# A change to a kernel

A Trainium2 kernel in raw Bass. Each change is traced through the code before it is run; then its result is given, and at the end why.

## The inputs

The reference program's inputs, by name, type and shape:

~~~text
x: float32 [32, 112, 256]
ctx_768: float32 [32, 375, 192]
L0_xattn_Wq: float32 [256, 1024]
L0_xattn_Wkv: float32 [192, 2048]
L0_xattn_Wproj: float32 [1024, 256]
L0_xattn_bproj: float32 [256]
L0_ffn_gate_w: float32 [256, 8]
L0_ffn_gate_up_w: float32 [8, 256, 1024]
L0_ffn_down_w: float32 [8, 512, 256]
~~~

## The kernel

This version passes the check below. Parts that the changes do not touch are left out, as marked.

~~~python
from contextlib import ExitStack
import numpy as np
import concourse.bass as bass
from concourse import mybir
from concourse.alu_op_type import AluOpType as ALU
F32 = mybir.dt.float32
F32R = mybir.dt.float32r
BF16 = mybir.dt.bfloat16
I32 = mybir.dt.int32
U32 = mybir.dt.uint32
ACT = mybir.ActivationFunctionType
AX = mybir.AxisListType
B, LQ, C = 32, 112, 256
LKV, CTX = 375, 192
H, DK = 16, 64
HD = H * DK
P = 128
NP = B // 2
KT, KR = 3, LKV // 3
LKE = LKV + 1
NJ = HD // P
HB = H // 2
CT = CTX - P
EPS = 1e-5
SCALE = DK ** -0.5
E, FF = 8, 512
TOK = B * LQ
CAP = TOK // P * P
assert CAP == TOK
STRIDE = CAP + P
NT = (2 * TOK + E * (P - 1)) // P
assert NT % 4 == 3
IDLE = NT - 2 * TOK // P
FJ = FF // P
def ahead(odd, step):
    out = []
    if step == 0 and odd:
        out += [("xT", 0), ("xT", 1)]
    if step % 2 == 1:
        out.append(("K", step // 2))
        if odd:
            out.append(("q", step // 2))
    if step in (2, 4, 6):
        out.append(("V", (1, step // 2 - 1)))
    if step in (10, 12, 14):
        out.append(("V", (0, step // 2 - 5)))
    if step == 8:
        out += [("yT", 0), ("yT", 1)]
    return [(odd, step, kind, a) for kind, a in out]
PAIR = [it for odd in (0, 1) for s in range(H) for it in ahead(odd, s)]
START = [(1, -1, "yT", 0), (1, -1, "yT", 1)] + [
    it for s in range(H) for it in ahead(1, s) if not (it[2] == "V" and it[3][0] == 1)]
LAST = [it for it in PAIR if it[2] not in ("q", "xT", "yT") and not (it[0] and it[2] == "K")
        and not (it[0] and it[2] == "V" and it[3][0] == 0)]
def n_split(items):
    return sum(it[2] != "V" for it in items)
class Ahead:
    def __init__(self, i):
        self.items = START if i is None else LAST if isinstance(i, int) and i == NP - 1 else PAIR
        k = 0 if i is None else i
        base = 0 if i is None else 1
        self.first = i is None
        self.n0 = base * len(START) + k * len(PAIR)
        self.split0 = base * n_split(START) + k * n_split(PAIR)
        self.v0 = base * (len(START) - n_split(START)) + k * (len(PAIR) - n_split(PAIR))
        self.bank0 = base * len(START) % 2
    def at(self, odd, step):
        return [k for k, it in enumerate(self.items) if it[0] == odd and it[1] == step]
    def find(self, odd, kind, a):
        return [k for k, it in enumerate(self.items) if (it[0], it[2], it[3]) == (odd, kind, a)][0]
    def bank(self, k):
        return (self.bank0 + k) % 2
    def made(self, k):
        return self.n0 + k + 1
    def split(self, k):
        return self.split0 + n_split(self.items[:k + 1])
    def values(self, k):
        return self.v0 + k + 1 - n_split(self.items[:k + 1])
    def split_in_pair_before(self, odd, kind, a):
        k = [n for n, it in enumerate(PAIR) if (it[0], it[2], it[3]) == (odd, kind, a)][0]
        return self.split0 - n_split(PAIR[k + 1:])
    def values_in_pair_before(self, odd, kind, a):
        k = [n for n, it in enumerate(PAIR) if (it[0], it[2], it[3]) == (odd, kind, a)][0]
        return self.v0 - (len(PAIR[k + 1:]) - n_split(PAIR[k + 1:]))
def known(v):
    return isinstance(v, int)
def there(v, end):
    return not known(v) or 0 <= v < end
def over_pairs(eng, body, first=1, end=NP - 1, tail=True):
    for i in range(first):
        body(i)
    with eng.Fori(first, end) as i:
        body(i)
    for i in range(end, NP):
        body(i)
    if tail:
        body(NP)
def over_tiles(body_of, eng):
    body_of(0)
    with eng.Fori(1, NT // 4) as i:
        body_of(i)
    body_of(NT // 4)
def row_at(t, b):
    return t[:, b, :] if known(b) else t[:, bass.ds(b, 1), :].rearrange("p o k -> p (o k)")
def dram_at(t, b):
    return t[b] if known(b) else t[bass.ds(b, 1)].rearrange("o q c -> (o q) c")
def attention_and_experts(nc, x, ctx_in, Wq, Wkv, Wproj, bproj, gate_w, gate_up_w, down_w, out):
    x2_dram = nc.dram_tensor("x2_scratch", [B, LQ, C], F32).ap()
    bins = nc.dram_tensor("bins", [E * STRIDE + IDLE * P, C], F32).ap()
    y_dram = nc.dram_tensor("expert_rows", [NT * P, C], F32).ap()
    with ExitStack() as stack:
        base = (nc.sbuf_base + 63) // 64 * 64
        size = (nc.sbuf_usable_end - base) // 64 * 64 - 64
        stack.enter_context(nc.sbuf_tensor("arena", [P, size // 4], F32))
        place = {"at": base + 64}
        def sb(name, shape, dt):
            bytes_ = int(np.prod(shape[1:])) * (2 if dt == BF16 else 4)
            t = nc.alloc_sbuf_tensor_at(name, shape, dt, offset=place["at"])
            place["at"] += (bytes_ + 31) // 32 * 32
            assert place["at"] <= base + size, name
            return t
        def sem(name):
            return stack.enter_context(nc.semaphore(name))
        ident = sb("ident", [P, P], F32)
        before = sb("before", [LQ, LQ], BF16)
# ... lines 126 to 143 left out
        shared_from = place["at"]
        WqH = sb("WqH", [P, 2, HD], F32R)
        WqL = sb("WqL", [P, 2, HD], F32R)
        WkvH = sb("WkvH", [P, 2 * HD], F32R)
        WkvL = sb("WkvL", [P, 2 * HD], F32R)
        WkvT = sb("WkvT", [P, 2 * HD], F32R)
        WkvU = sb("WkvU", [CT, 2 * HD], F32R)
        WpH = sb("WpH", [P, NJ, C], F32R)
        WpL = sb("WpL", [P, NJ, C], F32R)
        gw = sb("gw", [P, 2, E], F32)
        bias = sb("bias", [LQ, C], F32)
        y_sb = sb("y_sb", [KR, 2, KT, 2 * P], F32)
        yA_h = sb("yA_h", [P, 2, LKE], F32R)
        yA_l = sb("yA_l", [P, 2, LKE], F32R)
        yB = sb("yB", [P, 2, LKE], F32R)
        K_h = sb("K_h", [P, NJ, LKE], F32R)
        K_l = sb("K_l", [P, NJ, LKE], F32R)
        q_h = sb("q_h", [P, NJ, 2 * LQ], F32R)
        q_l = sb("q_l", [P, NJ, 2 * LQ], F32R)
        V = sb("V", [KR, KT, HD], F32)
        prob = sb("prob", [LQ, 2, LKV], F32)
        probT = sb("probT", [KR, 2, KT * LQ], F32)
        neg_max = sb("neg_max", [LQ, 2], F32)
        row_sum = sb("row_sum", [LQ, 2, HB], F32)
        inv_sum = sb("inv_sum", [LQ, HB], F32)
        O_sb = sb("O_sb", [LQ, HD], F32)
        OT_h = sb("OT_h", [P, NJ, LQ], F32R)
        OT_l = sb("OT_l", [P, NJ, LQ], F32R)
        x_sb = sb("x_sb", [LQ, 2, C], F32)
        xn = sb("xn", [LQ, 2, C], F32)
        xT_h = sb("xT_h", [P, 2, 2 * LQ], F32R)
        xT_l = sb("xT_l", [P, 2, 2 * LQ], F32R)
        stat1 = sb("stat1", [LQ, 2, 6], F32)
        mv1 = sb("mv1", [LQ, 2, 2], F32)
        std1 = sb("std1", [LQ, 2, 2], F32)
# ... lines 179 to 232 left out
        first_tile = sb("first_tile", [LQ, 2 * B], F32)
        banks = [stack.enter_context(nc.psum_tensor(f"bank{k}", [P, 512], F32)) for k in range(8)]
        S_ps, PT_ps, A_ps, O_ps, C_ps = banks[0:2], banks[2:4], banks[4:6], banks[6], banks[7]
        gate_ps, up_ps, hT_ps, hidT_ps = banks[0:2], banks[2:4], banks[4], banks[5]
        down_ps = banks[6:8]
        raw_in = [sem(f"raw_in{k}") for k in range(2)]
        small_in = sem("small_in")
        consts = sem("consts")
        passed = sem("passed")
        w_hi, w_lo = sem("w_hi"), sem("w_lo")
        y_in = [sem(f"y_in{k}") for k in range(2)]
        x_in = sem("x_in")
        xres_in = [sem(f"xres_in{k}") for k in range(2)]
        made = sem("made")
        hi_done, lo_done = sem("hi_done"), sem("lo_done")
        v_done = sem("v_done")
        scores_made, max_done, exp_done = sem("scores_made"), sem("max_done"), sem("exp_done")
        probT_made = sem("probT_made")
        probT_even, probT_odd = sem("probT_even"), sem("probT_odd")
        pv_made = sem("pv_made")
        inv_done, O_done = sem("inv_done"), sem("O_done")
        OT_made, OT_hi, OT_lo = sem("OT_made"), sem("OT_hi"), sem("OT_lo")
        proj_made, x2_done, x2_out = sem("proj_made"), sem("x2_done"), [sem("x2_out0"), sem("x2_out1")]
        st1, ag1, eps1, rs1, xn_done = sem("st1"), sem("ag1"), sem("eps1"), sem("rs1"), sem("xn_done")
        xb_done = sem("xb_done")
        st2, ag2, eps2, rs2, hn_done = sem("st2"), sem("ag2"), sem("eps2"), sem("rs2"), sem("hn_done")
        hnT_made, hnT_done = sem("hnT_made"), sem("hnT_done")
        logits_made, top_neg, gates_done = sem("logits_made"), sem("top_neg"), sem("gates_done")
        top_done, topi_done, topf_done = sem("top_done"), sem("topi_done"), sem("topf_done")
        onehot_done, chosen_done = sem("onehot_done"), sem("chosen_done")
        counts_made, binat_done, running_done = sem("counts_made"), sem("binat_done"), sem("running_done")
# ... lines 264 to 266 left out
        scattered = [sem("scattered0"), sem("scattered1")]
# ... lines 268 to 282 left out
        N_CONSTS = 18
        N_PLAN = 18
        block = stack.enter_context(nc.Block())
        @block.sync
        def _(sp):
            def load_y(b, slot):
                rows = ctx_in[b:b + 1] if known(b) else ctx_in[bass.ds(b, 1)]
                rows = rows.rearrange("o (k p) c -> p (o k) c", p=KR)
                sp.dma_start(y_sb[:, slot, :, 0:CTX], rows).then_inc(y_in[slot], 16)
                sp.dma_start(y_sb[:, slot, :, CTX:2 * P], rows[:, :, P:CTX]).then_inc(y_in[slot], 16)
            def load_x(pair):
                rows = x[bass.ds(2 * pair, 2)] if not known(pair) else x[2 * pair:2 * pair + 2]
                sp.dma_start(x_sb[:], rows.rearrange("b q c -> q b c")).then_inc(x_in, 16)
            sp.sem_inc(x2_out[1], 16)
            load_y(0, 0)
# ... lines 298 to 312 left out
            load_x(1)
            sp.wait_ge(made, a.made([k for k, it in enumerate(START) if it[2:] == ("yT", 1)][1]))
            load_y(3, 1)
            sp.wait_ge(consts, 1)
            for k in range(IDLE):
                r = E * STRIDE + k * P
                sp.dma_start(bins[r:r + P, :], zero[:]).then_inc(idle_out, 16)
            def pair(i):
                a = Ahead(i)
                if known(i) and i == NP - 2:
# ... lines 323 to 327 left out
                for odd in (0, 1):
# ... lines 329 to 336 left out
                    if not known(i) or i + 2 < NP:
                        sp.wait_ge(made, a.made(a.find(odd, "yT", 1)))
                        load_y(b + 4, odd)
                    if odd and (not known(i) or i + 2 < NP):
# ... lines 341 to 345 left out
            sp.wait_ge(gates_done, B)
            sp.wait_ge(x2_out[0], 16 * NP)
            sp.wait_ge(x2_out[1], 16 * NP + 16)
            sp.wait_ge(scattered[0], 32 * NP)
            sp.wait_ge(scattered[1], 32 * NP)
            sp.wait_ge(pads_out, 16 * E)
            sp.wait_ge(idle_out, 16 * IDLE)
            def load_rows(t, slot):
                r = sp.value_load(tile_row[0:1, t:t + 1] if known(t) else tile_row[0:1, bass.ds(t, 1)],
                                  min_val=0, max_val=E * STRIDE + (IDLE - 1) * P)
                sp.dma_start(h_in[:, slot, :], bins[bass.ds(r, P), :]).then_inc(h_in_ld[slot], 16)
            def load_x2(b, slot):
                sp.dma_start(g_x[:, slot, :], dram_at(x2_dram, b)).then_inc(gx_in[slot], 16)
# ... lines 359 to 362 left out
            def four_tiles(i):
                for k in range(4):
                    t = 4 * i + k
                    if there(t + 3, NT):
                        if not known(t) or t >= 1:
                            sp.wait_ge(hT_made, t)
                        load_rows(t + 3, (k + 3) % 4)
                    if there(t - 1, NT):
                        sp.wait_ge(y_done, t)
                        rows = y_dram[(t - 1) * P:t * P, :] if known(t) else y_dram[bass.ds(t * P - P, P), :]
                        sp.dma_start(rows, y_out[:, (k + 1) % 2, :]).then_inc(y_store[(k + 1) % 2], 16)
            over_tiles(four_tiles, sp)
            def last_four(i):
                for k in range(4):
                    b = 4 * i + k
                    sp.wait_ge(gout_done, b + 1)
                    sp.dma_start(dram_at(out, b), g_out[:, k, :]).then_inc(out_store[k], 16)
                    if not known(i) or i < B // 4 - 1:
                        load_x2(b + 4, k)
# ... lines 382 to 387 left out
        def _(pool):
# ... lines 389 to 396 left out
            for t in (yA_h, yA_l, yB):
                pool.memset(t[:, :, LKV:LKE].bitcast(F32), 0.0).then_inc(consts, 1)
            pool.iota(iota_e[:], [[1, E]], base=0, channel_multiplier=0,
                      allow_small_or_imprecise_dtypes=True).then_inc(consts, 1)
            pool.iota(iota_tile[:], [[P, CAP // P]], base=0, channel_multiplier=0,
                      allow_small_or_imprecise_dtypes=True).then_inc(consts, 1)
            pool.iota(iota_t[:], [[1, NT]], base=0, channel_multiplier=0,
                      allow_small_or_imprecise_dtypes=True).then_inc(consts, 1)
            pool.iota(iota_p[:], [[STRIDE, E]], base=0, channel_multiplier=1,
                      allow_small_or_imprecise_dtypes=True).then_inc(consts, 1)
            pool.wait_ge(consts, N_CONSTS - 3)
            pool.affine_select(out=ident[:], in_=ident[:], compare_op=ALU.not_equal, fill=1.0, base=0,
# ... lines 409 to 411 left out
            pool.affine_select(out=le_mask[:], in_=le_mask[:], compare_op=ALU.is_ge, fill=0.0, base=0,
                               pattern=[[1, E], [-1, E]], channel_multiplier=0).then_inc(consts, 1)
            def norm_x(pair):
                pool.wait_ge(ag1, 2 * pair + 2)
                pool.sem_inc(passed, 1)
                pool.tensor_scalar(std1[:, :, 0], mv1[:, :, 1], EPS, None, ALU.add).then_inc(eps1, 1)
                pool.wait_ge(eps1, pair + 1)
                pool.tensor_tensor(std1[:, :, 1], std1[:, :, 0], minus_half[:, 0:2], ALU.pow).then_inc(rs1, 1)
                if not known(pair) or pair > 0:
                    a = Ahead(pair - 2 if not known(pair) or pair > 1 else None)
                    pool.wait_ge(made, a.made(a.find(1, "xT", 1)))
                pool.wait_ge(rs1, pair + 1)
                pool.sem_inc(passed, 1)
                for r in range(2):
                    pool.tensor_scalar(xn[:, r, :], x_sb[:, r, :], mv1[:, r, 0:1], std1[:, r, 1:2],
                                       ALU.subtract, ALU.mult).then_inc(xn_done, 1)
            norm_x(0)
            def scatter(b, slot):
                pool.wait_ge(row_done, b + 1)
                pool.sem_inc(passed, 1)
                for k in range(2):
                    pool.indirect_dma_start(bins, bass.IndirectOffsetOnAxis(ap=bin_row[:, slot, k:k + 1], axis=0),
                                            hn[:, slot, :], None).then_inc(scattered[slot], 16)
            def split_expert(e):
                pool.wait_ge(wgu_raw[e], 16)
                pool.tensor_copy(Wgu[:, e, 0], Wgu[:, e, 1].bitcast(F32)).then_inc(wgu_hi, 1)
                pool.wait_ge(wgu_hi, e + 1)
                pool.tensor_tensor(Wgu[:, e, 1], Wgu[:, e, 1].bitcast(F32), Wgu[:, e, 0].bitcast(F32),
                                   ALU.subtract).then_inc(wgu_lo, 1)
            def pair(i):
                for odd in (0, 1):
                    b = 2 * i + odd
                    if there(b, B):
# ... lines 445 to 452 left out
                    if there(b - 1, B):
                        pool.wait_ge(ag2, b)
                        pool.sem_inc(passed, 1)
                        pool.tensor_scalar(std2[:, 0:1], mv2[:, 1:2], EPS, None, ALU.add).then_inc(eps2, 1)
                        pool.wait_ge(eps2, b)
                        pool.tensor_tensor(std2[:, 1:2], std2[:, 0:1], minus_half[:, 0:1], ALU.pow).then_inc(rs2, 1)
                        if not known(b) or b >= 3:
                            pool.wait_ge(scattered[1 - odd], 32 * (i - 1 + odd))
                        pool.wait_ge(rs2, b)
                        pool.sem_inc(passed, 1)
                        pool.tensor_scalar(hn[:, 1 - odd, :], x2[:, 1 - odd, :], mv2[:, 0:1], std2[:, 1:2],
                                           ALU.subtract, ALU.mult).then_inc(hn_done, 1)
                    if not odd and (not known(i) or i + 1 < NP):
                        norm_x(i + 1)
                    if known(i) and i == NP - 1 and not odd:
                        split_expert(0)
            over_pairs(pool, pair, 2)
            pool.wait_ge(plan, 1)
            for e in range(E):
                pool.indirect_dma_start(bins, bass.IndirectOffsetOnAxis(ap=pad_row[:, e:e + 1], axis=0),
                                        zero[:], None).then_inc(pads_out, 16)
            for e in range(1, E):
                split_expert(e)
            for k in range(2):
                pool.wait_ge(y_store[k], 16 * ((NT + 1 - k) // 2))
            def last_four(i):
                for s in range(4):
                    b = 4 * i + s
                    if not known(i) or i > 0:
                        pool.wait_ge(g_in[s], 32 * i)
                        pool.wait_ge(gout_done, b - 3)
                    pool.tensor_copy(row_now[:, s, :], row_at(row_of, b)).then_inc(row_ready, 1)
                    pool.wait_ge(row_ready, b + 1)
                    pool.sem_inc(passed, 1)
                    for k in range(2):
                        pool.indirect_dma_start(g_rows[:, s, k, :], None, y_dram,
                                                bass.IndirectOffsetOnAxis(ap=row_now[:, s, k:k + 1], axis=0)).then_inc(g_in[s], 16)
            last_four(0)
            with pool.Fori(1, B // 4) as i:
                last_four(i)
        @block.scalar
        def _(act):
            def hi_of_weight(dst, slot, loads, scale=1.0):
                act.wait_ge(raw_in[slot], 16 * loads)
                nc.scalar.mul(dst, raw[:, slot, :], scale).then_inc(w_hi, 1)
            def evacuate(a, k):
                odd, step, kind, arg = a.items[k]
                src = A_ps[a.bank(k)]
                act.wait_ge(made, a.made(k))
                if kind == "V":
                    half, t = arg
                    nc.scalar.copy(V[:, t, half * 512:half * 512 + 512], src[0:KR, :]).then_inc(v_done, 1)
                elif kind == "K":
                    nc.scalar.copy(K_h[:, arg, :], src[:, 0:LKE]).then_inc(hi_done, 1)
                elif kind == "q":
                    nc.scalar.copy(q_h[:, arg, :], src[:, 0:2 * LQ]).then_inc(hi_done, 1)
                elif kind == "yT":
                    slot = 0 if step < 0 else odd
                    dst = (yA_h if arg == 0 else yB)[:, slot, 0:LKV]
                    nc.scalar.copy(dst, src[:, 0:LKV]).then_inc(hi_done, 1)
                else:
                    nc.scalar.copy(xT_h[:, :, arg * LQ:arg * LQ + LQ],
                                   src[:, 0:2 * LQ].rearrange("p (k q) -> p k q", k=2)).then_inc(hi_done, 1)
            a = Ahead(None)
            evacuate(a, 0)
            evacuate(a, 1)
            hi_of_weight(WkvH[:], 0, 1)
            hi_of_weight(WkvT[:], 1, 2)
            evacuate(a, 2)
            evacuate(a, 3)
            hi_of_weight(WqH[:].rearrange("p k n -> p (k n)"), 0, 2, SCALE)
            for k in range(4, len(a.items)):
                evacuate(a, k)
            hi_of_weight(WpH[:].rearrange("p k n -> p (k n)"), 1, 3)
            def pair(i):
                a = Ahead(i) if there(i, NP) else None
                for odd in (0, 1):
                    b = 2 * i + odd
                    for s in range(H):
                        g = H * b + s
                        if there(g, B * H):
                            act.wait_ge(max_done, g + 1)
                            if not known(g) or g >= 2:
                                act.wait_ge(probT_made, g - 1)
                            nc.scalar.activation(prob[:, s % 2, :], S_ps[s % 2][0:LQ, 0:LKV], ACT.Exp,
                                                 bias=neg_max[:, s % 2:s % 2 + 1],
                                                 accum_out=row_sum[:, s // HB, s % HB:s % HB + 1]).then_inc(exp_done, 1)
                        items = a.at(odd, s) if a else []
                        for k in items[:1]:
                            evacuate(a, k)
                        if s % 2 == 1 and there(g - 1, B * H):
                            act.wait_ge(probT_made, g)
                            if not known(g) or g >= 3:
                                act.wait_ge(pv_made, g - 2)
                            nc.scalar.copy(probT[:, 0, :], PT_ps[0][0:KR, 0:KT * LQ]).then_inc(probT_even, 1)
                        if s in (3, 11) and there(b - (s == 3), B):
                            half = s == 3
                            n = 2 * (b - half) + half
                            act.wait_ge(OT_made, n + 1)
                            nc.scalar.copy(OT_h[:, 4 * half:4 * half + 4, :].rearrange("p j q -> p (j q)"),
                                           C_ps[:, 0:4 * LQ]).then_inc(OT_hi, 1)
                        for k in items[1:]:
                            evacuate(a, k)
                        if s == 13 and there(b - 1, B):
                            act.wait_ge(top_neg, b)
                            nc.scalar.activation(gates[:], C_ps[0:LQ, 0:E], ACT.Exp,
                                                 bias=neg_top[:, 0:1]).then_inc(gates_done, 1)
            over_pairs(act, pair)
            act.wait_ge(plan, N_PLAN)
            act.wait_ge(counts_made, B)
            act.wait_ge(x2_out[0], 16 * NP)
            act.wait_ge(x2_out[1], 16 * NP + 16)
            act.wait_ge(scattered[0], 32 * NP)
            act.wait_ge(scattered[1], 32 * NP)
            act.wait_ge(h_in_ld[2], 16)
            act.dma_start(Wd[:, 0:early].rearrange("p e k n -> p (e k) n"),
                          down_w[0:early].rearrange("e (k p) n -> p (e k) n", p=P)).then_inc(wd_in, 16)
            for e in range(1, E):
                act.dma_start(Wgu[:, e, 1].bitcast(F32),
                              gate_up_w[e].rearrange("(k p) n -> p k n", p=P)).then_inc(wgu_raw[e], 16)
            def hi_of_rows(t, slot):
                act.wait_ge(hT_made, t + 1)
                nc.scalar.copy(hT_h[:, slot].rearrange("p k n -> p (k n)"), hT_ps[:, 0:2 * P]).then_inc(hT_hi, 1)
            hi_of_rows(0, 0)
            def four_tiles(i):
                for k in range(4):
                    t = 4 * i + k
                    if there(t, NT):
                        act.wait_ge(gate_made, t + 1)
                        if not known(t) or t >= 1:
                            act.wait_ge(hid_done, t)
                        nc.scalar.activation(silu[:], gate_ps[k % 2][:], ACT.Silu).then_inc(silu_done, 1)
                    if there(t + 1, NT):
                        hi_of_rows(t + 1, (k + 1) % 2)
                    if there(t - 1, NT):
                        act.wait_ge(down_made, t)
                        if not known(t) or t >= 3:
                            act.wait_ge(y_store[(k + 1) % 2], 16 * (2 * i + (k - 1) // 2))
                        nc.scalar.copy(y_out[:, (k + 1) % 2, :], down_ps[(k + 1) % 2][:, 0:C]).then_inc(y_done, 1)
            over_tiles(four_tiles, act)
        @block.vector
        def _(dve):
            def norm_x(pair):
                dve.wait_ge(x_in, 16 * (pair + 1))
                if not known(pair) or pair > 0:
                    dve.wait_ge(xn_done, 2 * pair)
                for r in range(2):
                    nc.vector.bn_stats(stat1[:, r, :], x_sb[:, r, :]).then_inc(st1, 1)
                for r in range(2):
                    dve.wait_ge(st1, 2 * pair + 1 + r)
                    dve.sem_inc(passed, 1)
                    nc.vector.bn_aggr(mv1[:, r, :], stat1[:, r, :]).then_inc(ag1, 1)
            def low_part(a, k):
                odd, step, kind, arg = a.items[k]
                if kind == "V":
                    return
                src = A_ps[a.bank(k)]
                dve.wait_ge(hi_done, a.split(k))
                if kind == "K":
                    lo, ps, hi = K_l[:, arg, :], src[:, 0:LKE], K_h[:, arg, :]
                elif kind == "q":
                    lo, ps, hi = q_l[:, arg, :], src[:, 0:2 * LQ], q_h[:, arg, :]
                elif kind == "yT":
                    slot = 0 if step < 0 else odd
                    if arg == 0:
                        lo, ps, hi = yA_l[:, slot, 0:LKV], src[:, 0:LKV], yA_h[:, slot, 0:LKV]
                    else:
                        lo, ps, hi = yB[CT:P, slot, 0:LKV], src[CT:P, 0:LKV], yB[CT:P, slot, 0:LKV]
                else:
                    lo, hi = xT_l[:, :, arg * LQ:arg * LQ + LQ], xT_h[:, :, arg * LQ:arg * LQ + LQ]
                    ps = src[:, 0:2 * LQ].rearrange("p (k q) -> p k q", k=2)
                nc.vector.tensor_tensor(lo, ps, hi.bitcast(F32), ALU.subtract).then_inc(lo_done, 1)
            a = Ahead(None)
            low_part(a, 0)
            low_part(a, 1)
            norm_x(0)
            dve.wait_ge(w_hi, 1)
            nc.vector.tensor_tensor(WkvL[:], raw[:, 0, :], WkvH[:].bitcast(F32), ALU.subtract).then_inc(w_lo, 1)
            dve.wait_ge(w_hi, 2)
            nc.vector.tensor_tensor(WkvU[:], raw[0:CT, 1, :], WkvT[0:CT, :].bitcast(F32), ALU.subtract).then_inc(w_lo, 1)
            low_part(a, 2)
            low_part(a, 3)
            dve.wait_ge(w_hi, 3)
            nc.vector.scalar_tensor_tensor(WqL[:].rearrange("p k n -> p (k n)"), raw[:, 0, :], SCALE,
                                           WqH[:].rearrange("p k n -> p (k n)").bitcast(F32),
                                           ALU.mult, ALU.subtract).then_inc(w_lo, 1)
            for k in range(4, len(a.items)):
                low_part(a, k)
            dve.wait_ge(w_hi, 4)
            nc.vector.tensor_tensor(WpL[:].rearrange("p k n -> p (k n)"), raw[:, 1, :],
                                    WpH[:].rearrange("p k n -> p (k n)").bitcast(F32), ALU.subtract).then_inc(w_lo, 1)
            def invert_sums(n, k):
                dve.wait_ge(exp_done, HB * n + HB)
                nc.vector.reciprocal(inv_sum[:], row_sum[:, k, :]).then_inc(inv_done, 1)
            def normalise(n, k):
                dve.wait_ge(inv_done, n + 1)
                dve.wait_ge(pv_made, HB * n + HB)
                nc.vector.tensor_tensor(O_sb[:, k * 512:k * 512 + 512].rearrange("p (h d) -> p h d", h=HB),
                                        O_ps[0:LQ, :].rearrange("p (h d) -> p h d", h=HB),
                                        inv_sum[:].unsqueeze(2).to_broadcast([LQ, HB, DK]),
                                        ALU.mult).then_inc(O_done, 1)
            def residual(i, b, slot):
                dve.wait_ge(proj_made, b + 1)
                dve.wait_ge(xb_done, b + 1)
                if not known(b) or b >= 2:
                    dve.wait_ge(x2_out[slot], 16 * i)
                nc.vector.tensor_tensor(x2[:, slot, :], C_ps[0:LQ, 0:C], x_bias[:, slot, :], ALU.add).then_inc(x2_done, 1)
                dve.wait_ge(x2_done, b + 1)
                nc.vector.bn_stats(stat2[:], x2[:, slot, :]).then_inc(st2, 1)
                dve.wait_ge(st2, b + 1)
                dve.sem_inc(passed, 1)
                nc.vector.bn_aggr(mv2[:], stat2[:]).then_inc(ag2, 1)
            def choose(b):
                dve.wait_ge(gates_done, b + 1)
                dve.sem_inc(passed, 1)
                nc.vector.max(top[:], gates[:]).then_inc(top_done, 1)
                dve.wait_ge(top_done, b + 1)
                dve.sem_inc(passed, 1)
                nc.vector.max_index(top_i[:], top[:], gates[:]).then_inc(topi_done, 1)
            def mark(b):
# ... lines 673 to 683 left out
                dve.wait_ge(tinv_done, b + 1)
                nc.vector.tensor_scalar(row_at(share, b), top[:, 0:2], inv_top[:, 0:1], None, ALU.mult).then_inc(kept, 1)
            def assign(b, slot):
                dve.wait_ge(counts_made, b + 1)
# ... lines 688 to 698 left out
                nc.vector.tensor_copy(row_at(choice, b), top_f[:]).then_inc(kept, 1)
            def pair(i):
                a = Ahead(i) if there(i, NP) else None
                for odd in (0, 1):
                    b = 2 * i + odd
                    for s in range(H):
# ... lines 705 to 709 left out
                        if there(g, B * H):
                            dve.wait_ge(scores_made, g + 1)
                            nc.vector.tensor_reduce(neg_max[:, s % 2:s % 2 + 1], S_ps[s % 2][0:LQ, 0:LKV],
                                                    AX.X, ALU.max, negate=True).then_inc(max_done, 1)
                        items = a.at(odd, s) if a else []
                        for k in items[:1]:
# ... lines 716 to 721 left out
                        if s in (3, 11) and there(b - (s == 3), B):
                            half = int(s == 3)
                            dve.wait_ge(OT_hi, 2 * (b - half) + half + 1)
                            nc.vector.tensor_tensor(OT_l[:, 4 * half:4 * half + 4, :].rearrange("p j q -> p (j q)"),
                                                    C_ps[:, 0:4 * LQ],
                                                    OT_h[:, 4 * half:4 * half + 4, :].rearrange("p j q -> p (j q)").bitcast(F32),
                                                    ALU.subtract).then_inc(OT_lo, 1)
                        if s == 1 and there(b - 2, B):
                            assign(b - 2, odd)
# ... lines 731 to 737 left out
                        if there(b - 1, B):
                            if s == 13:
                                dve.wait_ge(logits_made, b)
                                nc.vector.tensor_reduce(neg_top[:], C_ps[0:LQ, 0:E], AX.X, ALU.max,
                                                        negate=True).then_inc(top_neg, 1)
                            if s == 14:
                                choose(b - 1)
# ... lines 745 to 754 left out
            def step(ins):
                done[0] += 1
                ins.then_inc(plan, 1)
                dve.wait_ge(plan, done[0])
# ... lines 759 to 784 left out
            def lo_of_rows(t, slot):
                dve.wait_ge(hT_hi, t + 1)
                nc.vector.tensor_tensor(hT_l[:, slot].rearrange("p k n -> p (k n)"), hT_ps[:, 0:2 * P],
                                        hT_h[:, slot].rearrange("p k n -> p (k n)").bitcast(F32),
                                        ALU.subtract).then_inc(hT_lo, 1)
            lo_of_rows(0, 0)
            def four_tiles(i):
                for k in range(4):
                    t = 4 * i + k
                    if there(t - 1, NT):
                        dve.wait_ge(hidT_made, t)
                        nc.vector.tensor_copy(hidT[:].rearrange("p j n -> p (j n)"), hidT_ps[:]).then_inc(hidT_done, 1)
                    if there(t + 1, NT):
                        lo_of_rows(t + 1, (k + 1) % 2)
                    if there(t, NT):
                        dve.wait_ge(silu_done, t + 1)
                        dve.wait_ge(up_made, t + 1)
                        nc.vector.tensor_tensor(hid[:], up_ps[k % 2][:], silu[:], ALU.mult).then_inc(hid_done, 1)
# ... lines 803 to 820 left out
        def _(pe):
            mm = nc.tensor.matmul
            def split_product(dst, pairs):
                todo = [(w, m) for wh, wl, mh, ml in pairs for w, m in ((wh, mh), (wh, ml), (wl, mh))]
                for n, (w, m) in enumerate(todo):
                    last = mm(dst, w, m, start=n == 0, stop=n == len(todo) - 1)
                return last
            def make(a, k, pair):
                odd, step, kind, arg = a.items[k]
                dst = A_ps[a.bank(k)]
                if not a.first or k >= 2:
                    if k >= 2:
                        if a.items[k - 2][2] == "V":
                            pe.wait_ge(v_done, a.values(k - 2))
                        else:
                            pe.wait_ge(lo_done, a.split(k - 2))
                    else:
                        pe.wait_ge(lo_done, a.split0 - 1 + k)
                slot = 1 - odd
                if kind == "yT":
                    slot = 0 if step < 0 else odd
                    pe.wait_ge(y_in[slot], 32 * (1 if a.first else pair + 2))
                    for t in range(KT):
                        last = nc.tensor.transpose(dst[:, t * KR:t * KR + KR], y_sb[:, slot, t, arg * P:arg * P + P],
                                                   ident[0:KR, 0:KR])
                elif kind == "xT":
                    pe.wait_ge(xn_done, 2 * (0 if a.first else pair + 1) + arg + 1)
                    for t in range(2):
                        last = nc.tensor.transpose(dst[:, t * LQ:t * LQ + LQ], xn[:, arg, t * P:t * P + P],
                                                   ident[0:LQ, 0:LQ])
                elif kind == "K":
                    if arg == 0:
                        pe.wait_ge(lo_done, context_split(a, odd))
                    c = slice(arg * P, arg * P + P)
                    last = product_ctx(dst[:, 0:LKE], c, slot, slice(0, LKE), True)
                elif kind == "q":
                    if arg == 0:
                        pe.wait_ge(lo_done, a.split(a.find(1, "xT", 1)))
                        if a.first:
                            pe.wait_ge(w_lo, 3)
# ... lines 861 to 863 left out
                else:
# ... lines 865 to 868 left out
                    last = product_ctx(dst[0:KR, :], c, slot, slice(t * KR, t * KR + KR), False)
                last.then_inc(made, 1)
            def product_ctx(dst, c, slot, rows, weights_stay):
                todo = [(WkvH[:, c], yA_h[:, slot, rows]), (WkvH[:, c], yA_l[:, slot, rows]),
                        (WkvL[:, c], yA_h[:, slot, rows]), (WkvT[:, c], yB[:, slot, rows]),
                        (WkvU[:, c], yB[0:CT, slot, rows])]
                for n, (w, y) in enumerate(todo):
                    last = mm(dst, w if weights_stay else y, y if weights_stay else w,
                              start=n == 0, stop=n == len(todo) - 1)
                return last
            def context_split(a, odd):
                if a.first:
                    return 2
                if odd:
                    return a.split(a.find(0, "yT", 1))
                return a.split_in_pair_before(1, "yT", 1)
            pe.wait_ge(consts, N_CONSTS)
            a = Ahead(None)
            for k in range(len(a.items)):
                if k == 4:
                    pe.wait_ge(w_lo, 2)
                make(a, k, None)
            def scores(a, i, odd, s, g):
                j, r = s // 2, s % 2
                if r == 0:
                    if odd:
                        pe.wait_ge(lo_done, a.split(a.find(0, "K", j)))
                    else:
                        pe.wait_ge(lo_done, a.split_in_pair_before(1, "q", j))
                if not known(g) or g >= 2:
                    pe.wait_ge(exp_done, g - 1)
                rows = slice(r * DK, r * DK + DK)
                q = slice(odd * LQ, odd * LQ + LQ)
                split_product(S_ps[r][0:LQ, 0:LKE], [(q_h[rows, j, q], q_l[rows, j, q], K_h[rows, j, :],
                                                      K_l[rows, j, :])]).then_inc(scores_made, 1)
            def turn_prob(i, odd, s, g):
                k, nth = (s - 1) % 2, 8 * (2 * i + odd) + (s - 1) // 2
                pe.wait_ge(exp_done, g + 1)
                if not known(g) or g >= 2:
                    pe.wait_ge(probT_odd if k else probT_even, nth)
                for t in range(KT):
                    last = nc.tensor.transpose(PT_ps[k][0:KR, t * LQ:t * LQ + LQ],
                                               prob[:, k, t * KR:t * KR + KR], ident[0:LQ, 0:LQ])
                last.then_inc(probT_made, 1)
            def weigh(a, i, odd, s, g):
                k, nth, head = s % 2, 8 * (2 * i + odd) + (s - 2) // 2, (s - 2) % H
                if head % HB == 0:
                    if not known(g) or g >= HB:
                        pe.wait_ge(O_done, 2 * (2 * i + odd) + head // HB)
                    if head:
                        pe.wait_ge(v_done, a.values(a.find(odd, "V", (1, KT - 1))))
                    elif odd:
                        pe.wait_ge(v_done, a.values(a.find(0, "V", (0, KT - 1))))
                    else:
                        pe.wait_ge(v_done, a.values_in_pair_before(1, "V", (0, KT - 1)))
                pe.wait_ge(probT_odd if k else probT_even, nth + 1)
                for t in range(KT):
                    last = mm(O_ps[0:LQ, head % HB * DK:head % HB * DK + DK], probT[:, k, t * LQ:t * LQ + LQ],
                              V[:, t, head * DK:head * DK + DK], start=t == 0, stop=t == KT - 1)
                last.then_inc(pv_made, 1)
            def turn_O(half):
                for j in range(4):
                    last = nc.tensor.transpose(C_ps[:, j * LQ:j * LQ + LQ],
                                               O_sb[:, (4 * half + j) * P:(4 * half + j) * P + P], ident[0:LQ, 0:LQ])
                last.then_inc(OT_made, 1)
            def after_attention(b, s, odd):
                if s == 1 and there(b - 2, B):
                    pe.wait_ge(chosen_done, b - 1)
                    pe.wait_ge(gates_done, b - 1)
                    mm(C_ps[0:LQ, 0:E], before[:], chosen[:], start=True, stop=True)
                    mm(C_ps[:, E:2 * E], ones[:], chosen[:], start=True, stop=True).then_inc(counts_made, 1)
                if s == 3 and there(b - 1, B):
                    pe.wait_ge(O_done, 2 * b)
# ... lines 942 to 944 left out
                if s == 5 and there(b - 1, B):
# ... lines 946 to 948 left out
                    split_product(C_ps[0:LQ, 0:C], [(OT_h[:, j, :], OT_l[:, j, :], WpH[:, j, :], WpL[:, j, :])
                                                    for j in range(NJ)]).then_inc(proj_made, 1)
                if s == 8 and there(b - 1, B):
                    pe.wait_ge(x2_done, b)
                    pe.wait_ge(hn_done, b)
                    for t in range(2):
                        last = nc.tensor.transpose(C_ps[:, t * LQ:t * LQ + LQ], hn[:, 1 - odd, t * P:t * P + P],
                                                   ident[0:LQ, 0:LQ])
                    last.then_inc(hnT_made, 1)
                if s == 11 and there(b, B):
                    pe.wait_ge(O_done, 2 * b + 1)
# ... lines 960 to 962 left out
                if s == 13 and there(b - 1, B):
# ... lines 964 to 968 left out
                    for t in range(2):
                        last = mm(C_ps[0:LQ, 0:E], hnT[:, t, :], gw[:, t, :], start=t == 0, stop=t == 1)
                    last.then_inc(logits_made, 1)
            def pair(i):
                a = Ahead(i) if there(i, NP) else None
                for odd in (0, 1):
# ... lines 975 to 992 left out
            def turn_rows(i, t, slot):
                pe.wait_ge(h_in_ld[slot], 16 * (i + 1))
                for j in range(2):
                    last = nc.tensor.transpose(hT_ps[:, j * P:j * P + P], h_in[:, slot, j * P:j * P + P], ident[:])
                last.then_inc(hT_made, 1)
            def experts_from(i, first, n):
                c = 4 * i + first + 1
                return nc.values_load_multi_w_load_instructions(
                    tile_expert[0:1, c:c + n] if known(i) else tile_expert[0:1, bass.ds(c, n)],
                    engines=(mybir.EngineType.PE,), min_val=0, max_val=E - 1)[1]
            def hidden(dst, e, slot, half):
                c = slice(half * FF, half * FF + FF)
                return split_product(dst, [(hT_h[:, slot, j, :], hT_l[:, slot, j, :], Wgu[:, e, 0, j, c], Wgu[:, e, 1, j, c])
                                           for j in range(2)])
            turn_rows(0, 0, 0)
            def four_tiles(i):
                experts = experts_from(i, -1, 4) + experts_from(i, 3, 1)
                for k in range(4):
# ... lines 1011 to 1018 left out
                    if there(t - 1, NT):
# ... lines 1020 to 1022 left out
                        for j in range(FJ):
                            last = nc.tensor.transpose(hidT_ps[:, j * P:j * P + P], hid[:, j * P:j * P + P], ident[:])
                        last.then_inc(hidT_made, 1)
                    if there(t + 1, NT):
                        turn_rows(i if k < 3 else i + 1, t + 1, (k + 1) % 4)
# ... lines 1028 to 1031 left out
                    if there(t - 1, NT):
# ... lines 1033 to 1038 left out
                        for j in range(FJ):
                            last = mm(down_ps[(k + 1) % 2][:, 0:C], hidT[:, j, :], Wd[:, experts[k], j, :],
                                      start=j == 0, stop=j == FJ - 1)
                        last.then_inc(down_made, 1)
            over_tiles(four_tiles, pe)
_INS = ["x", "ctx_768", "L0_xattn_Wq", "L0_xattn_Wkv", "L0_xattn_Wproj", "L0_xattn_bproj",
        "L0_ffn_gate_w", "L0_ffn_gate_up_w", "L0_ffn_down_w"]
def kernel(**inputs):
# ... lines 1047 to 1050 left out
    for name in _INS:
        a = np.ascontiguousarray(inputs[name])
        arrays[f"in_{name}"] = a
        args.append(nc.dram_tensor(f"in_{name}", a.shape, mybir.dt.from_np(a.dtype), kind="ExternalInput").ap())
    out = nc.dram_tensor("out", (B, LQ, C), F32, kind="ExternalOutput").ap()
# ... lines 1056 to 1059 left out
~~~

## The check

Each version is built for the chip and then run in the instruction-level simulator with its race detector on. The run must end, and the outputs must be finite and agree with the reference within bounds. A version can fail by a data race, a semaphore race, a deadlock, NaN or inf, wrong values, a read of memory that it has not written, or a refusal by the build. The simulator fills memory that was never written with NaN and refuses most reads of bytes that still belong to an earlier tile. The race detector takes semaphore waits and drains, with what follows from them, as order. Queue order serves between TensorE's matmuls and transposes, except in the row-tile case below; on another engine it does not order a compute instruction's write after an earlier compute instruction's read, whatever the distance. It also counts as data races, when nothing orders them, two engines on one PSUM bank and 32-partition quadrant, reads included; two matmuls from different row tiles of one tiling mode into one bank and quadrant; and two Pool instructions in which different Q7 cores both read or both write the same 16 partitions, the cores being counted from each operand's start partition. A wait on an engine's compute instruction covers its earlier compute instructions. Most reads of SBUF or PSUM bytes last written under another tensor's name are refused, padding included.

## Change 1, to the kernel above

~~~diff
--- before.py
+++ after.py
@@ -52,6 +52,7 @@
     it for s in range(H) for it in ahead(1, s) if not (it[2] == "V" and it[3][0] == 1)]
 LAST = [it for it in PAIR if it[2] not in ("q", "xT", "yT") and not (it[0] and it[2] == "K")
         and not (it[0] and it[2] == "V" and it[3][0] == 0)]
+HEAD_ROWS = [slice(0, DK), slice(DK, P)]
 def n_split(items):
     return sum(it[2] != "V" for it in items)
 class Ahead:
@@ -156,10 +157,10 @@
         yA_h = sb("yA_h", [P, 2, LKE], F32R)
         yA_l = sb("yA_l", [P, 2, LKE], F32R)
         yB = sb("yB", [P, 2, LKE], F32R)
-        K_h = sb("K_h", [P, NJ, LKE], F32R)
-        K_l = sb("K_l", [P, NJ, LKE], F32R)
+        K_hl = sb("K_hl", [P, H, LKE], F32R)
         q_h = sb("q_h", [P, NJ, 2 * LQ], F32R)
         q_l = sb("q_l", [P, NJ, 2 * LQ], F32R)
+        q_hh = sb("q_hh", [P, H, 2 * LQ], F32R)
         V = sb("V", [KR, KT, HD], F32)
         prob = sb("prob", [LQ, 2, LKV], F32)
         probT = sb("probT", [KR, 2, KT * LQ], F32)
@@ -245,6 +246,7 @@
         xres_in = [sem(f"xres_in{k}") for k in range(2)]
         made = sem("made")
         hi_done, lo_done = sem("hi_done"), sem("lo_done")
+        q_twice = sem("q_twice")
         v_done = sem("v_done")
         scores_made, max_done, exp_done = sem("scores_made"), sem("max_done"), sem("exp_done")
         probT_made = sem("probT_made")
@@ -426,6 +428,17 @@
                     pool.tensor_scalar(xn[:, r, :], x_sb[:, r, :], mv1[:, r, 0:1], std1[:, r, 1:2],
                                        ALU.subtract, ALU.mult).then_inc(xn_done, 1)
             norm_x(0)
+            def double_q(a, of_pair, j):
+                pool.wait_ge(hi_done, a.split(a.find(1, "q", j)))
+                pool.sem_inc(passed, 1)
+                for n in range(4):
+                    r, rows = n // 2, HEAD_ROWS[n % 2]
+                    pool.tensor_copy(q_hh[rows, 2 * j + r, :],
+                                     q_h[HEAD_ROWS[r], j, :].bitcast(F32)).then_inc(q_twice, 1)
+                    pool.wait_ge(q_twice, 4 * (NJ * of_pair + j) + n + 1)
+                    pool.sem_inc(passed, 1)
+            for j in range(NJ):
+                double_q(Ahead(None), 0, j)
             def scatter(b, slot):
                 pool.wait_ge(row_done, b + 1)
                 pool.sem_inc(passed, 1)
@@ -466,6 +479,9 @@
                         norm_x(i + 1)
                     if known(i) and i == NP - 1 and not odd:
                         split_expert(0)
+                    if odd and (not known(i) or i < NP - 1):
+                        for j in range(NJ):
+                            double_q(Ahead(i), i + 1, j)
             over_pairs(pool, pair, 2)
             pool.wait_ge(plan, 1)
             for e in range(E):
@@ -495,7 +511,7 @@
             def hi_of_weight(dst, slot, loads, scale=1.0):
                 act.wait_ge(raw_in[slot], 16 * loads)
                 nc.scalar.mul(dst, raw[:, slot, :], scale).then_inc(w_hi, 1)
-            def evacuate(a, k):
+            def evacuate(a, k, pair=0):
                 odd, step, kind, arg = a.items[k]
                 src = A_ps[a.bank(k)]
                 act.wait_ge(made, a.made(k))
@@ -503,8 +519,12 @@
                     half, t = arg
                     nc.scalar.copy(V[:, t, half * 512:half * 512 + 512], src[0:KR, :]).then_inc(v_done, 1)
                 elif kind == "K":
-                    nc.scalar.copy(K_h[:, arg, :], src[:, 0:LKE]).then_inc(hi_done, 1)
+                    for r, rows in enumerate(HEAD_ROWS):
+                        last = nc.scalar.copy(K_hl[rows, 2 * arg + r, :], src[rows, 0:LKE])
+                    last.then_inc(hi_done, 1)
                 elif kind == "q":
+                    if not a.first:
+                        act.wait_ge(q_twice, 4 * (NJ * pair + arg + 1))
                     nc.scalar.copy(q_h[:, arg, :], src[:, 0:2 * LQ]).then_inc(hi_done, 1)
                 elif kind == "yT":
                     slot = 0 if step < 0 else odd
@@ -539,7 +559,7 @@
                                                  accum_out=row_sum[:, s // HB, s % HB:s % HB + 1]).then_inc(exp_done, 1)
                         items = a.at(odd, s) if a else []
                         for k in items[:1]:
-                            evacuate(a, k)
+                            evacuate(a, k, i)
                         if s % 2 == 1 and there(g - 1, B * H):
                             act.wait_ge(probT_made, g)
                             if not known(g) or g >= 3:
@@ -552,7 +572,7 @@
                             nc.scalar.copy(OT_h[:, 4 * half:4 * half + 4, :].rearrange("p j q -> p (j q)"),
                                            C_ps[:, 0:4 * LQ]).then_inc(OT_hi, 1)
                         for k in items[1:]:
-                            evacuate(a, k)
+                            evacuate(a, k, i)
                         if s == 13 and there(b - 1, B):
                             act.wait_ge(top_neg, b)
                             nc.scalar.activation(gates[:], C_ps[0:LQ, 0:E], ACT.Exp,
@@ -609,7 +629,11 @@
                 src = A_ps[a.bank(k)]
                 dve.wait_ge(hi_done, a.split(k))
                 if kind == "K":
-                    lo, ps, hi = K_l[:, arg, :], src[:, 0:LKE], K_h[:, arg, :]
+                    for r, rows in enumerate(HEAD_ROWS):
+                        last = nc.vector.tensor_tensor(K_hl[HEAD_ROWS[1 - r], 2 * arg + r, :], src[rows, 0:LKE],
+                                                       K_hl[rows, 2 * arg + r, :].bitcast(F32), ALU.subtract)
+                    last.then_inc(lo_done, 1)
+                    return
                 elif kind == "q":
                     lo, ps, hi = q_l[:, arg, :], src[:, 0:2 * LQ], q_h[:, arg, :]
                 elif kind == "yT":
@@ -895,12 +919,13 @@
                         pe.wait_ge(lo_done, a.split(a.find(0, "K", j)))
                     else:
                         pe.wait_ge(lo_done, a.split_in_pair_before(1, "q", j))
+                        pe.wait_ge(q_twice, 4 * (NJ * i + j + 1))
                 if not known(g) or g >= 2:
                     pe.wait_ge(exp_done, g - 1)
-                rows = slice(r * DK, r * DK + DK)
                 q = slice(odd * LQ, odd * LQ + LQ)
-                split_product(S_ps[r][0:LQ, 0:LKE], [(q_h[rows, j, q], q_l[rows, j, q], K_h[rows, j, :],
-                                                      K_l[rows, j, :])]).then_inc(scores_made, 1)
+                dst, rows = S_ps[r][0:LQ, 0:LKE], HEAD_ROWS[r]
+                mm(dst, q_hh[:, s, q], K_hl[:, s, :], start=True, stop=False)
+                mm(dst, q_l[rows, j, q], K_hl[rows, s, :], start=False, stop=True).then_inc(scores_made, 1)
             def turn_prob(i, odd, s, g):
                 k, nth = (s - 1) % 2, 8 * (2 * i + odd) + (s - 1) // 2
                 pe.wait_ge(exp_done, g + 1)
~~~

### Trace

1. The diff, hunk by hunk.
- `HEAD_ROWS` = partitions 0:64 and 64:128.
- `K_h`, `K_l` [P, 8, 376] become `K_hl` [P, 16, 376]; `q_hh` [P, 16, 224] is new.
- New semaphore `q_twice`.
- Pool: `double_q` makes four copies from `q_h` to `q_hh` per j, after `norm_x(0)`, and at the end of each odd half for i < 15.
- ACT: `evacuate` takes `pair`; K goes out as two half copies; later q waits on `q_twice`. Two call sites pass `i`.
- DVE: K's low part is two subtractions that write the opposite half.
- PE: `scores` waits on `q_twice` and issues two matmuls instead of three.

2. Space. `K_hl` takes 16·376·4 = 24064 bytes, just what `K_h` and `K_l` took. `q_hh` adds 14336. The printed list from `WqH` to `std1` comes to about 171.7 KB (168 KiB) with it. Lines 126-143 and 179-232 (staging, routing, expert layout) are left out, so the total cannot be formed; nothing printed shows an overflow.

3. Does the packed product equal the old one? Head s = 2j+r. ACT puts K_h in `K_hl[HEAD_ROWS[r], s]`; DVE puts `src[rows] - K_hl[rows]` in `K_hl[HEAD_ROWS[1 - r], s]`. Copies n = 0..3 take r = n//2 and destination half n%2, so heads 2j and 2j+1 hold q_h of their own 64 rows in both halves. The 128-row matmul yields q_h·K_h + q_h·K_l for either r. The second, `q_l[rows, j, q]` with `K_hl[rows, s, :]`, adds q_l·K_h. Those are the three old terms. The first has `start=True`, the second accumulates over the same region.

4. Row tiles: does a 64-row matmul follow a 128-row one into one bank and quadrant illegally? For r=1 the second sits at rows 64:128, the first spans 0:128. The counted fault is two different row tiles of one tiling mode; these have different tile heights and overlapping rows. The Trainium skill's PSUM page likewise names row tiles of one tiling mode, and the tensor page has matmuls start and complete in program order. `product_ctx` already mixes 128 rows with `WkvU`'s 64 in one bank, at row 0 only. The row-64 form remains the least familiar access, yet it does not meet the stated condition.

5. Operand legality. The DVE subtraction reads PSUM and SBUF at the same start partition and writes at 64 or 0, all quadrant-aligned; only one tensor input is PSUM. It has one SBUF input, so the two-SBUF-input hang does not apply. Pool reads and writes SBUF only. F32R outputs from F32 bitcasts match `split_expert`.

6. Counts of `q_twice`. START: j=0 gives 1..4, j=7 gives 29..32. `double_q(Ahead(0), 1, 0)` waits 4·8+1 = 33 up to 36. Pair i=14 makes set 15, ending at 4·(120+8) = 512. PE in pair 0, j=0 asks 4; pair 1, j=0 asks 36; pair 15, j=7 asks 512. Odd halves carry no wait, but the even half of that pair has already waited for the same j on the same queue. All increments come from Pool, each awaited before the next, so no wait can be met by a different increment.

7. Pool cores. n=1 writes 64:128 with cores counted from partition 64, while the earlier `xn` writes use cores counted from 0. The wait after n=0 covers all earlier Pool instructions; n=2 reads 64:128 after the wait on n=1; the wait after n=3 comes before any next full-width instruction. The check's demand for an order between such compute instructions is met.

8. Write after read on `q_h`. In pair i ACT overwrites slice j after `q_twice >= 4*(NJ*pair + arg + 1)`, which is the fourth copy for pair i. q is the second item at its step, so `evacuate(a, k, i)` in the `items[1:]` loop passes the right i; START sets `a.first` and writes fresh bytes. DVE's earlier read of `q_h` for `q_l` precedes PE's lo_done wait, hence `made`.

9. Write after read on `q_hh`. Could Pool overwrite heads 2j, 2j+1 while odd scores read them? Pool waits for `hi_done` of q(1, j), ACT waited for `made` of that q, and PE issues it at odd step 2j+1. The exact place of scores against make lies in left-out `pair` lines 975-992, but the same reads formerly touched `q_h[rows, j]`, which ACT overwrites upon that same `made`; the new chain is that one lengthened by `hi_done`. K_hl follows the same chain through `made`.

10. Partial signals. Only the second of ACT's two K copies increments `hi_done`, and only DVE's second increments `lo_done`. A wait on a compute instruction covers the engine's earlier compute instructions, so both halves are covered. DVE r=0 writes [64:128, 2j]; r=1 reads [64:128, 2j+1]: different bytes. Increment totals per item stay one, so `split` counts hold.

11. Deadlock at the start? Pool sits in START `double_q` until ACT evacuates all START q. That needs `xn_done` from `norm_x(0)` and the constants, both issued earlier on Pool. It closes.

12. Deadlock in pairs? In pair 0, odd, Pool finishes `hn` for b=0 (needed by PE at s=8 of b=1) before `double_q`. The q items need xT at odd step 0, fed by `norm_x(1)` in the even half. `double_q` then follows steps 1..15. PE at pair 1, s=0 needs 36, available once q(1,0) of pair 0 was copied. Pool's pair 1 even work (`norm_x(2)`, hn for b=1) is needed only later. ACT's wait in pair 1, odd, wants counts finished at the end of Pool's pair 0. Left-out Pool lines 445-452 cannot be traced. At i=15 and the tail no `double_q` runs, and LAST has no q. No cycle appears.

13. First reads. All 128 partitions, 16 heads and 224 columns of `q_hh` are written before count 32; `K_hl` gets both halves over 376 columns per item. Nothing is read unwritten.

14. Weighing. No printed line gives a fault. The riskiest new access is Pool's overwrite of `q_hh` against PE's odd scores, closed by `pool.wait_ge(hi_done, a.split(a.find(1, "q", j)))` after ACT's `made` wait; next come the mixed-height matmuls and the unseen space total. The forecast is that the version passes.

Verdict before the run: it passes the check (chance of passing: 83 in 100).

### Result

The version failed with a data race.

~~~text
RaceCondition: Serialization hazard (Pool instruction with Q7 core 4 reading SBUF partitions 64-79 then Pool instruction with Q7 core 0 reading SBUF partitions 64-79): the earlier instruction completes at semaphore $164 >= 32 and engine Pool has only waited for $164 >= 0 when the current instruction issues; two Q7 cores both reading, or both writing, the same 16 SBUF partitions at the same time can corrupt data and hang the Pool engine (seen on trn2 hardware). Make the Pool engine wait for the earlier instruction's completion before it issues the current one.
Earlier instruction:
I-954 :  PL DMACopy out=[dt.float32@bins_set:[[256, 30592], [1, 256]]] in=[dt.float32@hn_105_set+256:[[512, 112], [1, 256]], dt.int32@bin_row_121_set+3:[[4, 112], [1, 1]], R[Pool_last_index_952]] queue=qPoolDynamic mode=Copy oob_is_err=True cce_op=AluOpType.bypass single_packet=False ant_dge_precooked=False  update:S[scattered1]+=16
Current instruction:
I-972 :  PL TensorCopy out=[dt.float32r@q_hh_85_set+224:[[3584, 64], [1, 224]]] in=[dt.float32@q_h_83_set+114688:[[1792, 64], [1, 224]]]  update:S[q_twice]++1
~~~

## Trying a fix

The earlier line is `scatter(1, 1)`'s second `indirect_dma_start`, at i=1, odd; from partition 0, core 4 reads 64-79. The current line is `double_q`'s n=2 copy for j=0: output head 1, source `q_h[HEAD_ROWS[r], j, :]` with r=1, starting at partition 64 (114688 = 64·1792), so core 0 reads 64-79. The added source slice `HEAD_ROWS[1]` sets it off. `q_twice` waits cover Pool's computes, not this DMA, which completes at `scattered[1]` 32. Just before, Pool waits only for `scattered[0]`: 32·(i-1+1) = 32·i. By the end of odd half i, slot 1 likely has i scatters, or 32·i. Pool must wait for that before `double_q`; once before the j loop is enough, since the loop issues no DMA. START precedes every scatter, and no other printed Pool compute starts at 64.

~~~diff
--- before.py
+++ after.py
@@ -481,4 +481,6 @@
                         split_expert(0)
                     if odd and (not known(i) or i < NP - 1):
+                        if not known(i) or i > 0:
+                            pool.wait_ge(scattered[1], 32 * i)
                         for j in range(NJ):
                             double_q(Ahead(i), i + 1, j)
~~~

The wait completes every slot-1 scatter issued so far; the existing wait does the same for slot 0, so no Pool DMA should remain when a copy starts at partition 64. The DMAs depend on no later Pool work, so no cycle arises, and no storage is added. The count 32·i rests on the left-out scatter call, but the message's 32 at i=1 agrees. A later fault may still be hidden. Chance of passing: 88 in 100.

The patched version passed the check.

The pass confirms that the wait for `scattered[1]` orders the scatter before the copies; how it fares on a chip was not run. It cures the fault but gives up overlap of the scatter with j=0's n=0 and n=1, which read from partition 0. "No other printed Pool compute starts at 64" holds only outside `double_q`: n=1 writes there and n=3 does both. That the scatter runs at i=1, odd, rests on left-out lines.

## Why change 1 failed

The deciding rule is the check's: two Pool instructions in which different Q7 cores both read the same 16 partitions must be ordered, the cores being counted from each operand's start partition. A DMA completes on its own semaphore, so the waits on `hi_done` and `q_twice` do not cover it.

The message says that such reads at the same time can corrupt data and hang the Pool engine, as seen on trn2. How often this scatter and this copy would overlap on a chip was not measured.

The passing kernel also left slot 1 unwaited there, but its printed Pool work beside scatters starts at partition 0, so the same core serves each partition.

The trace in hindsight. Step 7 went wrong: "the wait after n=0 covers all earlier Pool instructions". That holds for Pool's compute instructions; it was extended unchecked to Pool's indirect DMAs, whose completion is `.then_inc(scattered[slot], 16)`. The step compared `double_q` only with `xn` writes and with its own copies, never with `scatter`.

The printed code showed the gap. Pool itself waits on `scattered` before rewriting `hn`, so a scatter can still be open when later Pool instructions issue. Copies n = 2 and n = 3 read from partition 64, the first Pool reads printed there that shift the core count.

Step 12 followed Pool's order for deadlock only, and step 14 ranked the PE reads of `q_hh` as riskiest, passing over this pair. The space sum, the counts 4, 36 and 512 and the packed product recount correctly, and the patched version passed with them unchanged.

To carry over. When a change adds Pool instructions, or changes where their operands start, compare them with every Pool instruction still open, DMAs included. Where the start partitions make different Q7 cores both read, or both write, the same 16 partitions, Pool must wait for the earlier instruction's completion. For an earlier DMA, a wait on its own full semaphore count closes the pair; a wait on other copies does not.
